# A change to a kernel

A Trainium2 kernel in Tile for eight cores. Each change is traced through the code before it is run; then its result is given, and at the end why.

## The inputs

From the reference program:

~~~python
kernel_name = 'mk_seq_preln_d1_jaxref_r4_a006e2'
~~~

The reference program's inputs, by name, type and shape, before any split over the cores:

~~~text
L0_attn_x: bfloat16 [2, 2048, 256]
L0_attn_wq: bfloat16 [256, 256]
L0_attn_bq: bfloat16 [256]
L0_attn_wk: bfloat16 [256, 256]
L0_attn_bk: bfloat16 [256]
L0_attn_wv: bfloat16 [256, 256]
L0_attn_bv: bfloat16 [256]
L0_attn_wo: bfloat16 [256, 256]
L0_attn_bo: bfloat16 [256]
L0_attn_w3d: bfloat16 [3, 256]
L0_attn_b3d: bfloat16 [3]
L0_ffn_gate_w: bfloat16 [8, 256]
L0_ffn_gate_bias: bfloat16 [8]
L0_ffn_w1: bfloat16 [8, 256, 256]
L0_ffn_w3: bfloat16 [8, 256, 256]
L0_ffn_w2: bfloat16 [8, 256, 256]
L0_ffn_sw1: bfloat16 [512, 256]
L0_ffn_sw3: bfloat16 [512, 256]
L0_ffn_sw2: bfloat16 [256, 512]
~~~

## The kernel

This version passes the check below.

~~~python
from concourse import mybir
import concourse.bass as bass
from concourse.replica_groups import PhysicalAddress, get_dma_mask_from_physical, logical_to_physical_core_id
BF = mybir.dt.bfloat16
F32 = mybir.dt.float32
ACT = mybir.ActivationFunctionType
OP = mybir.AluOpType
AX = mybir.AxisListType
GROUPS = [list(range(8))]
def input_shard_spec():
    return {"L0_attn_x": ("core_a", None, None)}
def kernel(tc, ins, outs):
    nc = tc.nc
    out = outs[0]
    ins = {k: v[tuple(slice(None) for _ in v.shape)] for k, v in ins.items()}
    x = ins["L0_attn_x"][0]
    EN = mybir.EngineType
    with (
        tc.sbuf_pool(name="const", bufs=1) as cp,
        tc.sbuf_pool(name="work", bufs=2) as wk,
        tc.psum_pool(name="pab", bufs=4) as pab,
        tc.psum_pool(name="pacc", bufs=2) as pacc,
        tc.psum_pool(name="pmisc", bufs=2) as pmisc,
        tc.manual_schedule(engines={EN.Activation, EN.DVE, EN.PE, EN.Pool}),
    ):
        def bank(name="bank", dt=F32, shape=None):
            return pab.tile(shape or [128, 512 if dt == F32 else 1024], dt, name=name, tag="bank")
        def acc(name="acc", shape=None):
            return pacc.tile(shape or [128, 512], F32, name=name, tag="acc")
        def misc(dt=F32, shape=None):
            return pmisc.tile(shape or [128, 512 if dt == F32 else 1024], dt, name="misc", tag="misc")
        xk = cp.tile([128, 16, 256], BF, name="xk")
        xv = x.rearrange("(t p) d -> p t d", p=128)
        def load_x(eng, g):
            eng.dma_start(out=xk[:, 4 * g:4 * g + 4, :], in_=xv[:, 4 * g:4 * g + 4, :])
        w3n = cp.tile([3, 256], BF, name="w3n")
        won = cp.tile([128, 2, 256], BF, name="won")
        wvn = cp.tile([128, 2, 256], BF, name="wvn")
        nc.scalar.dma_start(out=w3n[:], in_=ins["L0_attn_w3d"])
        load_x(nc.sync, 0)
        load_x(nc.sync, 1)
        load_x(nc.sync, 2)
        load_x(nc.sync, 3)
        nc.sync.dma_start(out=won[:], in_=ins["L0_attn_wo"].rearrange("(t p) d -> p t d", p=128))
        nc.sync.dma_start(out=wvn[:], in_=ins["L0_attn_wv"].rearrange("(t p) d -> p t d", p=128))
        bob = cp.tile([128, 256], BF, name="bob")
        nc.sync.dma_start(out=bob[:], in_=ins["L0_attn_bo"].partition_broadcast(128))
        bvc = cp.tile([128, 2, 1], BF, name="bvc")
        nc.sync.dma_start(out=bvc[:], in_=ins["L0_attn_bv"].rearrange("(t p o) -> p t o", p=128, o=1))
        gwn = cp.tile([8, 256], BF, name="gwn")
        nc.sync.dma_start(out=gwn[:], in_=ins["L0_ffn_gate_w"])
        gbb = cp.tile([128, 8], BF, name="gbb")
        nc.sync.dma_start(out=gbb[:], in_=ins["L0_ffn_gate_bias"].partition_broadcast(128))
        sw1T = cp.tile([128, 2, 512], BF, name="sw1T")
        sw3T = cp.tile([128, 2, 512], BF, name="sw3T")
        sw2T = cp.tile([128, 4, 256], BF, name="sw2T")
        nc.sync.dma_start_transpose(out=sw1T[:], in_=ins["L0_ffn_sw1"])
        nc.sync.dma_start_transpose(out=sw3T[:], in_=ins["L0_ffn_sw3"])
        nc.sync.dma_start_transpose(out=sw2T[:], in_=ins["L0_ffn_sw2"])
        wT = {}
        for k in ("w1", "w3", "w2"):
            wT[k] = [cp.tile([128, 2, 1024], BF, name=f"{k}T{i}") for i in range(2)]
        for i in range(2):
            for k in ("w1", "w3", "w2"):
                src = ins["L0_ffn_" + k].rearrange("e a b -> (e a) b")
                nc.sync.dma_start_transpose(out=wT[k][i][:], in_=src[i * 1024:(i + 1) * 1024, :])
        ident = cp.tile([128, 128], BF, name="ident")
        nc.gpsimd.memset(ident[:], 0.0)
        nc.gpsimd.affine_select(out=ident[:], in_=ident[:], compare_op=OP.not_equal, fill=1.0,
                                base=0, pattern=[[-1, 128]], channel_multiplier=1)
        eps = cp.tile([128, 1], F32, name="eps")
        nc.vector.memset(eps[:], 1e-5)
        dum = cp.tile([128, 1], F32, name="dum")
        nc.scalar.activation(dum[:], eps[:], ACT.Sqrt)
        ones = cp.tile([128, 1], BF, name="ones")
        nc.vector.memset(ones[:], 1.0)
        KR = cp.tile([128, 16, 18], BF, name="KR")
        QR = cp.tile([128, 16, 18], BF, name="QR")
        nc.vector.memset(KR[:, :, 15:18], 1.0)
        nc.vector.memset(QR[:, :, 12:15], 1.0)
        wp = cp.tile([128, 2, 7], BF, name="wp")
        nc.vector.memset(wp[:, :, 6:7], 1.0)
        mhalf = cp.tile([128, 2], F32, name="mhalf")
        nc.vector.memset(mhalf[:], -0.5)
        c_v = nc.vector.partition_id() % 4
        pid_g = nc.gpsimd.partition_id()
        xq = cp.tile([128, 4, 256], BF, name="xq")
        xqv = x.rearrange("(s r c) d -> r s c d", s=4, r=128, c=4)
        nc.gpsimd.dma_start(out=xq[:].unsqueeze(2), in_=xqv[:, :, bass.ds(pid_g % 4, 1), :])
        xT = cp.tile([128, 2, 2048], BF, name="xT")
        xn = cp.tile([128, 16, 256], BF, name="xn")
        ss = cp.tile([128, 16], F32, name="ss")
        KT = cp.tile([128, 2048], BF, name="KT")
        QT = cp.tile([128, 512], BF, name="QT")
        nc.vector.memset(KT[:], 0.0)
        nc.vector.memset(QT[:], 0.0)
        junk_a = cp.tile([128, 256], BF, name="junk_a")
        junk_v = cp.tile([128, 256], BF, name="junk_v")
        def ss_act(t):
            nc.scalar.activation(junk_a[:], xk[:, t, :], ACT.Square, accum_out=ss[:, t:t + 1])
        def ss_dve(t):
            nc.vector.tensor_tensor_reduce(out=junk_v[:], in0=xk[:, t, :], in1=xk[:, t, :], scale=1.0, scalar=0.0,
                                           op0=OP.mult, op1=OP.add, accum_out=ss[:, t:t + 1])
        def trans_x(g, h):
            px = bank("px", BF) if h else misc(BF)
            for t in range(4):
                nc.tensor.transpose(px[:, t * 128:t * 128 + 128], xk[:, 4 * g + t, h * 128:(h + 1) * 128], ident[:])
            (nc.vector.tensor_copy if h and g < 3 else nc.scalar.copy)(xT[:, h, g * 512:(g + 1) * 512], px[:, 0:512])
        pps = {}
        mr = {}
        def normalise_act(b, t0, t1):
            mean, rstd = mr[b]
            nb = wk.tile([128, 8], F32, name="nb")
            nc.vector.scalar_tensor_tensor(out=nb[:], in0=mean[:], scalar=-1.0, in1=rstd[:], op0=OP.mult, op1=OP.mult)
            for t in range(t0, t1):
                nc.scalar.activation(xn[:, 8 * b + t, :], xk[:, 8 * b + t, :], ACT.Identity, bias=nb[:, t:t + 1], scale=rstd[:, t:t + 1])
        def normalise(b, t0=0):
            mean, rstd = mr[b]
            for t in range(t0, 8):
                nc.vector.tensor_scalar(out=xn[:, 8 * b + t, :], in0=xk[:, 8 * b + t, :], scalar1=mean[:, t:t + 1],
                                        scalar2=rstd[:, t:t + 1], op0=OP.subtract, op1=OP.mult)
                yield
        def ss_pool(t0, n):
            sqp = cp.tile([128, n, 256], F32, name=f"sqp{t0}")
            nc.gpsimd.tensor_tensor(out=sqp[:], in0=xk[:, t0:t0 + n, :], in1=xk[:, t0:t0 + n, :], op=OP.mult)
            for w in (128, 64):
                nc.gpsimd.tensor_tensor(out=sqp[:, :, 0:w], in0=sqp[:, :, 0:w], in1=sqp[:, :, w:2 * w], op=OP.add)
            return lambda: nc.vector.reduce_sum(ss[:, t0:t0 + n], sqp[:, :, 0:64], axis=AX.X)
        def pos(g):
            b = g // 2
            if b not in pps:
                pps[b] = acc("ppos", [128, 8, 7])
            for t in range(4 * g, 4 * g + 4):
                for h in range(2):
                    nc.tensor.matmul(pps[b][:, t - 8 * b, :], lhsT=xT[:, h, t * 128:(t + 1) * 128],
                                     rhs=wp[:, h, :], start=h == 0, stop=h == 1)
        def chain(b):
            T = slice(8 * b, 8 * b + 8)
            pp = pps[b]
            def tl(nm, *sh):
                return wk.tile([128, 8, *sh], F32, name=nm)
            mean, m2, var, std, rstd = tl("mean"), tl("m2"), tl("var"), tl("std"), tl("rstd")
            nc.vector.tensor_scalar(out=mean[:], in0=pp[:, :, 6], scalar1=1.0 / 256, scalar2=None, op0=OP.mult)
            yield
            nc.vector.scalar_tensor_tensor(out=m2[:], in0=mean[:], scalar=256.0, in1=mean[:], op0=OP.mult, op1=OP.mult)
            yield
            nc.vector.tensor_tensor(out=var[:], in0=ss[:, T], in1=m2[:], op=OP.max)
            yield
            nc.vector.tensor_tensor(out=var[:], in0=var[:], in1=m2[:], op=OP.subtract)
            nc.scalar.activation(std[:], var[:], ACT.Sqrt, bias=eps[:], scale=1.0 / 256)
            yield
            yield
            nc.vector.reciprocal(rstd[:], std[:])
            mr[b] = (mean, rstd)
            yield
            P6 = tl("P6", 6)
            nc.vector.tensor_tensor(out=P6[:], in0=pp[:, :, 0:6], in1=rstd[:].unsqueeze(2).to_broadcast([128, 8, 6]), op=OP.mult)
            yield
            nc.vector.tensor_copy(KR[:, T, 0:6], P6[:])
            yield
            nc.vector.tensor_tensor(out=KR[:, T, 6:12], in0=P6[:], in1=KR[:, T, 0:6], op=OP.subtract)
            qv = QR[:, T, 0:12].rearrange("p t (a h i) -> p t a h i", a=2, h=2)
            for h in range(2):
                nc.vector.tensor_scalar(out=qv[:, :, :, h, :], in0=KR[:, T, 6 * h:6 * h + 6].rearrange("p t (a i) -> p t a i", a=2),
                                        scalar1=-2.0, scalar2=None, op0=OP.mult)
            yield
            pt, sq, nn, n2 = tl("pt", 3), tl("sq", 3), tl("nn"), tl("n2")
            nc.vector.tensor_tensor(out=pt[:], in0=KR[:, T, 0:3], in1=KR[:, T, 6:9], op=OP.add)
            yield
            nc.vector.scalar_tensor_tensor(out=sq[:], in0=pt[:], scalar=1.0 + 2.0 ** -19, in1=pt[:], op0=OP.mult, op1=OP.mult)
            yield
            nc.vector.reduce_sum(nn[:], sq[:], axis=AX.X)
            yield
            nc.vector.tensor_copy(KR[:, T, 12], nn[:])
            yield
            nc.vector.tensor_tensor(out=n2[:], in0=nn[:], in1=KR[:, T, 12], op=OP.subtract)
            yield
            nc.vector.tensor_copy(KR[:, T, 13], n2[:])
            yield
            nc.vector.tensor_tensor(out=KR[:, T, 14], in0=n2[:], in1=KR[:, T, 13], op=OP.subtract)
            yield
            nc.vector.tensor_copy(QR[:, T, 15:18], KR[:, T, 12:15])
            yield
        def trans_kq(b):
            pk = [bank("pk", BF) for _ in range(2)]
            for t in range(4):
                nc.tensor.transpose(pk[0][0:18, t * 128:(t + 1) * 128], KR[:, 8 * b + t, :], ident[:])
            if b == 0:
                nc.scalar.copy(KT[0:18, 0:512], pk[0][0:18, 0:512])
            pq = bank("pq")
            for t in range(8):
                nc.tensor.matmul(pq[0:18, t * 32:(t + 1) * 32], lhsT=QR[:, 8 * b + t, :], rhs=sel[:], start=True, stop=True)
            for t in range(4):
                nc.tensor.transpose(pk[1][0:18, t * 128:(t + 1) * 128], KR[:, 8 * b + 4 + t, :], ident[:])
            yield
            nc.vector.tensor_copy(QT[0:18, b * 256:(b + 1) * 256], pq[0:18, 0:256])
            yield
            if b:
                nc.vector.tensor_copy(KT[0:18, 1024:1536], pk[0][0:18, 0:512])
            nc.vector.tensor_copy(KT[0:18, b * 1024 + 512:b * 1024 + 1024], pk[1][0:18, 0:512])
            yield
        def cols(H, kt):
            full = 4 if H == 0 else 12
            if kt < full:
                return kt * 256, 256, H * 256
            return full * 256 + (kt - full) * 128, 128, H * 256 + 128
        NKT = (8, 16)
        NC = (1536, 3584)
        Dm = [cp.tile([128, NC[H]], F32, name=f"D{H}") for H in range(2)]
        Em = [cp.tile([128, NC[H]], BF, name=f"E{H}") for H in range(2)]
        def dist(H, banks=()):
            kt = 0
            banks = list(banks)
            while kt < NKT[H]:
                pg = banks.pop(0)() if banks else bank("pdist")
                o0, n, _ = cols(H, kt)
                for off in range(0, 512, n):
                    _, _, qo = cols(H, kt)
                    nc.tensor.matmul(pg[:, off:off + n], lhsT=KT[:, kt * 128:(kt + 1) * 128],
                                     rhs=QT[:, qo:qo + n], start=True, stop=True)
                    kt += 1
                nc.scalar.activation(Dm[H][:, o0:o0 + 512], pg[:], ACT.Sqrt)
                yield
        woT = cp.tile([128, 2, 256], BF, name="woT")
        gwT = cp.tile([128, 2, 8], BF, name="gwT")
        Wvo = cp.tile([128, 2, 256], BF, name="Wvo")
        bias = cp.tile([128, 256], F32, name="bias")
        xr = cp.tile([128, 4, 256], F32, name="xr")
        def weights_pe():
            pw2 = misc(BF)
            for h in range(2):
                for o in range(2):
                    nc.tensor.transpose(pw2[:, h * 256 + o * 128:h * 256 + (o + 1) * 128],
                                        won[:, o, h * 128:(h + 1) * 128], ident[:])
            for h in range(2):
                nc.tensor.transpose(pw2[:, 512 + h * 8:512 + h * 8 + 8], gwn[:, h * 128:(h + 1) * 128], ident[0:8, 0:8])
            yield
            nc.scalar.copy(woT[:].rearrange("p h o -> p (h o)"), pw2[:, 0:512])
            nc.scalar.copy(gwT[:].rearrange("p h e -> p (h e)"), pw2[:, 512:528])
            yield
        def weights_vo():
            pm = misc()
            for dh in range(2):
                for h in range(2):
                    nc.tensor.matmul(pm[:, dh * 256:(dh + 1) * 256], lhsT=wvn[:, h, dh * 128:(dh + 1) * 128],
                                     rhs=woT[:, h, :], start=h == 0, stop=h == 1)
            yield
            nc.vector.tensor_copy(Wvo[:].rearrange("p h o -> p (h o)"), pm[:])
            yield
        def weights_bias():
            pb = acc("pb")
            for h in range(2):
                nc.tensor.matmul(pb[:, 0:256], lhsT=bvc[:, h, :].to_broadcast([128, 128]), rhs=woT[:, h, :],
                                 start=h == 0, stop=h == 1)
            nc.vector.tensor_tensor(out=bias[:], in0=pb[:, 0:256], in1=bob[:], op=OP.add)
            for h in range(2):
                nc.gpsimd.tensor_tensor(out=xr[:, 2 * h:2 * h + 2, :], in0=xq[:, 2 * h:2 * h + 2, :],
                                        in1=bias[:].unsqueeze(1).to_broadcast([128, 2, 256]), op=OP.add)
        wsum = cp.tile([3, 1], F32, name="wsum")
        nc.vector.reduce_sum(wsum[:], w3n[:], axis=AX.X)
        wmean = cp.tile([3, 1], F32, name="wmean")
        nc.vector.tensor_scalar(out=wmean[:], in0=wsum[:], scalar1=1.0 / 256, scalar2=None, op0=OP.mult)
        w3c = cp.tile([3, 256], BF, name="w3c")
        nc.vector.tensor_scalar(out=w3c[:], in0=w3n[:], scalar1=wmean[:], scalar2=None, op0=OP.subtract)
        sel = cp.tile([128, 32], BF, name="sel")
        nc.vector.tensor_copy(sel[:].unsqueeze(2), ident[:].rearrange("p (r c) -> p r c", c=4)[:, :, bass.ds(c_v, 1)])
        ss_act(0)
        ss_act(1)
        fin6 = ss_pool(6, 2)
        ss_dve(2)
        trans_x(0, 0)
        pw = acc("pw", [128, 2, 4])
        for h in range(2):
            nc.tensor.matmul(pw[:, h, 0:3], lhsT=w3c[:, h * 128:(h + 1) * 128], rhs=ident[0:3, 0:3], start=True, stop=True)
        nc.vector.tensor_copy(wp[:, :, 0:3], pw[:, :, 0:3])
        nc.vector.tensor_copy(wp[:, :, 3:6], pw[:, :, 0:3])
        trans_x(0, 1)
        ss_act(4)
        ss_dve(3)
        trans_x(1, 0)
        trans_x(1, 1)
        ss_act(5)
        fin6()
        ss_fin = ss_pool(12, 4)
        stair = cp.tile([128, 904], BF, name="stair")
        nc.gpsimd.memset(stair[:], 1.0)
        nc.gpsimd.affine_select(out=stair[:], in_=stair[:], compare_op=OP.is_ge, fill=0.0,
                                base=-384, pattern=[[1, 904]], channel_multiplier=-1)
        tie = cp.tile([128, 8], F32, name="tie")
        nc.gpsimd.iota(tie[:], pattern=[[1, 8]], base=0, channel_multiplier=0, allow_small_or_imprecise_dtypes=True)
        mask = cp.tile([128, 4, 128], BF, name="mask")
        for j in range(4):
            nc.gpsimd.tensor_copy(
                mask[:, j, :].unsqueeze(2),
                stair[:, 384 - 128 * j:384 - 128 * j + 512].rearrange("p (r c) -> p r c", c=4)[:, :, bass.ds(pid_g % 4, 1)])
        res = [cp.tile([128, 2, 8, 256], BF, name=f"res{H}") for H in range(2)]
        for H in range(2):
            nc.gpsimd.memset(res[H][:, :, 1:8, :], 0.0)
        pos(0)
        trans_x(2, 0)
        pos(1)
        c0, c1 = chain(0), chain(1)
        for _ in range(4):
            next(c0)
        trans_x(2, 1)
        trans_x(3, 0)
        for _ in range(3):
            next(c0)
        trans_x(3, 1)
        next(c0)
        pos(2)
        pos(3)
        for t in range(8, 12):
            ss_act(t)
        next(c0)
        next(c0)
        for _ in range(2):
            next(c0)
        normalise_act(0, 0, 1)
        next(c1)
        next(c0)
        next(c1)
        for _ in c0:
            pass
        ss_fin()
        wpe, wvo = weights_pe(), weights_vo()
        next(wpe)
        kq0, kq1 = trans_kq(0), trans_kq(1)
        next(kq0)
        next(c1)
        next(kq0)
        next(c1)
        next(kq0)
        next(wpe)
        for _ in dist(0):
            pass
        next(wvo)
        n0 = normalise(0, 1)
        next(c1)
        next(c1)
        for _ in c1:
            next(n0, None)
        gbt = cp.tile([128, 8], F32, name="gbt")
        nc.vector.scalar_tensor_tensor(out=gbt[:], in0=tie[:], scalar=-1e-7, in1=gbb[:], op0=OP.mult, op1=OP.add)
        weights_bias()
        warm = bank("warm")
        for _ in range(4):
            nc.tensor.matmul(warm[:], lhsT=xT[:, 0, 0:128], rhs=xT[:, 0, 0:512], start=True, stop=True)
        next(kq1)
        for _ in n0:
            pass
        x2 = cp.tile([128, 4, 256], F32, name="x2")
        x2T = [cp.tile([128, 2, 256], BF, name=f"x2T{H}") for H in range(2)]
        gates = {}
        def exps(H):
            kt = 0
            while kt < NKT[H]:
                o0, n, _ = cols(H, kt)
                k = 2 if H and kt < 4 else 4
                o1 = o0 + k * n
                nc.scalar.activation(Em[H][:, o0:o1], Dm[H][:, o0:o1], ACT.Exp, scale=-0.25)
                kt += k
        def masks(H, slots=(0, 1)):
            for s in slots:
                o0, n, _ = cols(H, 4 * (2 * H + s))
                v = Em[H][:, o0:o0 + 4 * n].rearrange("p (k n) -> p k n", k=4)[:, :, 0:128]
                nc.vector.tensor_tensor(out=v, in0=v, in1=mask[:], op=OP.mult)
        def attend(H):
            pu = acc("pu")
            pd = misc(F32, [128, 2])
            last = NKT[H] - 1
            for kt in range(NKT[H]):
                o, n, qo = cols(H, kt)
                q0 = qo - H * 256
                for h in range(2):
                    nc.tensor.matmul(pu[:, h * 256 + q0:h * 256 + q0 + n], lhsT=xn[:, kt, h * 128:(h + 1) * 128],
                                     rhs=Em[H][:, o:o + n], start=kt == 0 and h == 0, stop=kt == last and h == 1)
                for s in range(q0 // 128, 2):
                    e0 = o + s * 128 - q0
                    nc.tensor.matmul(pd[:, s:s + 1], lhsT=Em[H][:, e0:e0 + 128], rhs=ones[:],
                                     start=kt == 0 and s == 0, stop=kt == last and s == 1)
                yield
            rden = wk.tile([128, 2], F32, name="rden")
            ub = [wk.tile([128, 2, 128], BF, name=f"ub{s}") for s in range(2)]
            for s in range(2):
                nc.vector.tensor_copy(ub[s][:], pu[:].rearrange("p (h s q) -> p h s q", h=2, s=2)[:, :, s, :])
            nc.vector.reciprocal(rden[:], pd[:])
            yield
            po = [misc(F32, [128, 256]) for _ in range(2)]
            for s in range(2):
                for h in range(2):
                    nc.tensor.matmul(po[s][:], lhsT=ub[s][:, h, :], rhs=Wvo[:, h, :], start=h == 0, stop=h == 1)
            yield
            st2 = wk.tile([128, 2, 6], F32, name="st2")
            mv = wk.tile([128, 2, 2], F32, name="mv")
            for s in range(2):
                nc.vector.scalar_tensor_tensor(out=x2[:, 2 * H + s, :], in0=po[s][:],
                                               scalar=rden[:, s:s + 1], in1=xr[:, 2 * H + s, :], op0=OP.mult, op1=OP.add)
                yield
            for s in range(2):
                nc.vector.bn_stats(out=st2[:, s, :], in_=x2[:, 2 * H + s, :])
                yield
            for s in range(2):
                nc.vector.bn_aggr(out=mv[:, s, :], in_=st2[:, s, :])
            yield
            r2 = wk.tile([128, 2], F32, name="r2")
            ve = wk.tile([128, 2], F32, name="ve")
            nc.vector.tensor_scalar(out=ve[:], in0=mv[:, :, 1], scalar1=1e-5, scalar2=None, op0=OP.add)
            nc.gpsimd.tensor_tensor(out=r2[:], in0=ve[:], in1=mhalf[:], op=OP.pow)
            yield
            x2n = wk.tile([128, 2, 256], BF, name="x2n")
            for s in range(2):
                nc.vector.tensor_scalar(out=x2n[:, s, :], in0=x2[:, 2 * H + s, :], scalar1=mv[:, s, 0:1],
                                        scalar2=r2[:, s:s + 1], op0=OP.subtract, op1=OP.mult)
                yield
            pt2 = misc(BF)
            for h in range(2):
                for s in range(2):
                    nc.tensor.transpose(pt2[:, h * 256 + s * 128:h * 256 + s * 128 + 128],
                                        x2n[:, s, h * 128:(h + 1) * 128], ident[:])
            (nc.scalar.copy if H else nc.vector.tensor_copy)(x2T[H][:].rearrange("p h q -> p (h q)"), pt2[:, 0:512])
            yield
            pl = misc(F32, [128, 2, 8])
            for s in range(2):
                for h in range(2):
                    nc.tensor.matmul(pl[:, s, :], lhsT=x2T[H][:, h, s * 128:(s + 1) * 128], rhs=gwT[:, h, :],
                                     start=h == 0, stop=h == 1)
            def t28(nm, dt=F32):
                return wk.tile([128, 2, 8], dt, name=nm)
            def bc(v):
                return v.unsqueeze(2).to_broadcast([128, 2, 8])
            yield
            mx = wk.tile([128, 2], F32, name="mx")
            nc.vector.reduce_max(mx[:], pl[:], axis=AX.X)
            yield
            lg, si, dd, ex, sc, sb, m8 = (t28(nm) for nm in ("lg", "si", "dd", "ex", "sc", "sb", "m8"))
            gt = t28("gt")
            nc.vector.scalar_tensor_tensor(out=lg[:], in0=pl[:], scalar=-1.0, in1=bc(mx[:]), op0=OP.add, op1=OP.subtract)
            nc.scalar.activation(si[:], lg[:], ACT.Silu)
            yield
            nc.vector.tensor_tensor(out=dd[:], in0=lg[:], in1=si[:], op=OP.subtract)
            yield
            nc.vector.reciprocal(dd[:], dd[:])
            yield
            nc.vector.tensor_tensor(out=ex[:], in0=si[:], in1=dd[:], op=OP.mult)
            yield
            sm = wk.tile([128, 2], F32, name="sm")
            rs = wk.tile([128, 2], F32, name="rs")
            nc.vector.reduce_sum(sm[:], ex[:], axis=AX.X)
            yield
            for s in range(2):
                nc.vector.scalar_tensor_tensor(out=sb[:, s, :], in0=gbt[:], scalar=sm[:, s:s + 1], in1=ex[:, s, :],
                                               op0=OP.mult, op1=OP.add)
            nc.vector.reciprocal(rs[:], sm[:])
            yield
            for s in range(2):
                nc.vector.max(out=m8[:, s, :], in_=sb[:, s, :])
            nc.vector.tensor_tensor(out=sc[:], in0=ex[:], in1=bc(rs[:]), op=OP.mult)
            yield
            for s in range(2):
                nc.vector.scalar_tensor_tensor(out=gt[:, s, :], in0=sb[:, s, :], scalar=m8[:, s, 1:2], in1=sc[:, s, :],
                                               op0=OP.is_ge, op1=OP.mult)
            gates[H] = gt
            yield
        ov = out.rearrange("b (s r c) d -> b s r (c d)", s=4, r=128, c=4)
        def store(H, s, engines):
            for b in range(2):
                engines[b].dma_start(out=ov[b, 2 * H + s],
                                     in_=res[H][:, s, 4 * b:4 * b + 4, :].rearrange("p c d -> p (c d)"))
        def send(cc, H, slots):
            for arm in tc.SwitchCoreId([EN.Pool], n=128):
                rank = arm.logical % 8
                root = arm.logical - rank
                phys = [logical_to_physical_core_id(root + r, arm.node_id_4) for r in range(8)]
                masks_ = [get_dma_mask_from_physical(phys[r], phys[0]) for r in range(8)]
                to = PhysicalAddress.from_phys(phys[0], node_id=arm.node_id_4)
                if not rank and H == 0:
                    cc.wait_entry_barrier(synchronizes=[])
                for s in slots:
                    if rank:
                        cc.remote_dma(res[H][:, s, rank, :], res[H][:, s, 0, :], remote_sem=cc.sems[2 * H + s],
                                      pid=to.pnc, routing_id=to.rid, dma_engine_mask=masks_[rank])
                    else:
                        cc.wait_inc(cc.sems[2 * H + s], sum(m.bit_count() for m in masks_[1:]), acquire=[res[H][:, s, 1:8, :]])
        def ffn(H, s0, ns, lag, pool, merge, order):
            py = {}
            hs, ab_ = {}, {}
            lead = order[0] == 0
            yd = cp.tile([128, ns, 256], F32, name=f"yd{H}{s0}")
            yp = cp.tile([128, ns, 256], F32, name=f"yp{H}{s0}")
            nq = 128 * ns
            Q = slice(s0 * 128, s0 * 128 + nq)
            xs = x2[:, 2 * H + s0:2 * H + s0 + ns, :]
            final = res[H][:, s0:s0 + ns, 0, :]
            def up(r):
                ab = [bank("pa"), bank("pb")]
                e = order[r]
                for which in range(2):
                    for it in range(2):
                        for kh in range(2):
                            if e < 0:
                                w = (sw1T, sw3T)[which][:, kh, (2 * (e + 2) + it) * 128:(2 * (e + 2) + it + 1) * 128]
                            else:
                                w = wT[("w1", "w3")[which]][e // 4][:, kh, (e % 4) * 256 + it * 128:(e % 4) * 256 + it * 128 + 128]
                            nc.tensor.matmul(ab[which][:, it * nq:(it + 1) * nq], lhsT=w, rhs=x2T[H][:, kh, Q],
                                             start=kh == 0, stop=kh == 1)
                ab_[r] = ab
            def act(r):
                ab = ab_.pop(r)
                n = 2 * nq
                s_ = wk.tile([128, 512], BF, name="sil", bufs=3)
                nc.scalar.activation(s_[:, 0:n], ab[0][:, 0:n], ACT.Silu)
                h_ = wk.tile([128, 512], BF, name="hh", bufs=4)
                hs[r] = h_
                nc.vector.tensor_tensor(out=h_[:, 0:n], in0=s_[:, 0:n], in1=ab[1][:, 0:n], op=OP.mult)
                yield
            def down(r):
                h_ = hs.pop(r)
                e = order[r]
                py[e] = py.pop(-2) if e == -1 else acc("py")
                for it in range(2):
                    for tt in range(ns):
                        if e < 0:
                            w = sw2T[:, 2 * (e + 2) + it, :]
                        else:
                            w = wT["w2"][e // 4][:, it, (e % 4) * 256:(e % 4 + 1) * 256]
                        nc.tensor.matmul(py[e][:, tt * 256:(tt + 1) * 256], lhsT=h_[:, it * nq + tt * 128:it * nq + tt * 128 + 128],
                                         rhs=w, start=e != -1 and it == 0 and tt == 0, stop=e != -2 and it == 1 and tt == ns - 1)
            def collect(r):
                e = order[r]
                if e == -2:
                    return
                p = py.pop(e)
                g = gates[H]
                if e == -1:
                    nc.vector.tensor_tensor(out=final if r == 9 else yd[:], in0=p[:, 0:256 * ns].rearrange("p (s d) -> p s d", s=ns),
                                            in1=yd[:] if r == 9 else xs, op=OP.add)
                elif e in pool:
                    z = yp if e == pool[0] and not lead else wk.tile([128, ns, 256], F32, name=f"z{ns}")
                    for tt in range(ns):
                        nc.scalar.activation(z[:, tt, :], p[:, tt * 256:(tt + 1) * 256], ACT.Copy, scale=g[:, s0 + tt, e:e + 1])
                    if lead or e != pool[0]:
                        nc.gpsimd.tensor_tensor(out=yp[:], in0=xs if e == pool[0] else yp[:], in1=z[:], op=OP.add)
                    if r == 9:
                        nc.gpsimd.tensor_tensor(out=final, in0=yd[:], in1=yp[:], op=OP.add)
                else:
                    for tt in range(ns):
                        nc.vector.scalar_tensor_tensor(out=final[:, tt, :] if r == 9 else yd[:, tt, :], in0=p[:, tt * 256:(tt + 1) * 256],
                                                       scalar=g[:, s0 + tt, e:e + 1], in1=yp[:, tt, :] if lead and e == len(pool) else yd[:, tt, :],
                                                       op0=OP.mult, op1=OP.add)
                if e == merge:
                    nc.vector.tensor_tensor(out=yd[:], in0=yd[:], in1=yp[:], op=OP.add)
            up(0)
            yield
            yield from act(0)
            for r in range(1, 10):
                up(r)
                yield
                if r >= lag:
                    down(r - lag)
                yield
                yield from act(r)
                if r >= lag:
                    collect(r - lag)
                yield
            for r in range(10 - lag, 10):
                down(r)
                yield
                collect(r)
                yield
        def go(g, n=1):
            for _ in range(n):
                next(g, None)
        exps(0)
        masks(0, (0,))
        aA, aB = attend(0), attend(1)
        go(aA, 2)
        next(kq1)
        masks(0, (1,))
        for _ in kq1:
            pass
        d1 = dist(1, [lambda: bank("pdist")] * 4 + [acc])
        n1 = normalise(1)
        fA = ffn(0, 0, 2, 2, (0, 2, 4, 5, 6, 7), None, (-2, -1, *range(8)))
        f2 = ffn(1, 0, 1, 2, (1, 3), 5, (-2, -1, *range(8)))
        f3 = ffn(1, 1, 1, 2, (0,), None, (*range(8), -2, -1))
        go(d1, 1)
        go(aA, 1)
        go(d1, 1)
        go(aA, 1)
        go(d1, 1)
        go(wvo)
        go(n1, 2)
        go(aA, 2)
        go(d1, 1)
        go(aA, 2)
        go(d1, 3)
        for _ in d1:
            raise AssertionError
        exps(1)
        go(n1, 2)
        go(aA)
        go(aA)
        warm = bank("warm")
        for _ in range(9):
            nc.tensor.matmul(warm[:], lhsT=xT[:, 0, 0:128], rhs=xT[:, 0, 0:512], start=True, stop=True)
        go(aA, 6)
        go(n1, 3)
        go(aB, 4)
        go(aA, 2)
        go(aA)
        masks(1, (0,))
        go(aB, 2)
        go(aA)
        go(fA)
        go(aB, 2)
        go(aA, 2)
        go(n1)
        masks(1, (1,))
        go(aB, 2)
        go(aA, 3)
        go(fA, 2)
        go(aA, 4)
        go(aB, 4)
        go(fA, 3)
        go(aB, 2)
        go(fA, 2)
        go(aB)
        go(fA, 2)
        go(fA, 2)
        go(aB)
        go(fA, 2)
        go(aB, 2)
        go(fA, 3)
        go(aB, 2)
        go(fA)
        go(aB, 2)
        go(fA, 4)
        go(fA, 3)
        go(aB, 2)
        go(fA)
        go(fA, 3)
        go(aB)
        go(fA)
        go(fA)
        go(aB, 3)
        go(fA, 2)
        go(aB, 2)
        go(fA)
        go(fA, 3)
        go(aB, 2)
        go(fA)
        go(f2)
        go(fA)
        go(f2)
        go(aB)
        go(f2)
        go(fA, 2)
        go(f2, 2)
        go(aB, 2)
        go(f2)
        go(f2, 4)
        go(fA)
        go(f2, 4)
        with tc.collective(replica_groups=GROUPS, shared_outs=[res[0][:], res[1][:]], sems=4) as cc:
            send(cc, 0, (0, 1))
            for s in range(2):
                store(0, s, (nc.sync, nc.sync))
            for _ in aB:
                raise AssertionError
            go(f2, 24)
            go(f3)
            go(f2)
            go(f3)
            go(f2)
            go(f3)
            go(f2)
            go(f3, 3)
            go(f2)
            send(cc, 1, (0,))
            store(1, 0, (nc.sync, nc.sync))
            for _ in f3:
                pass
            nc.sync.dma_start(out=ov[0, 3][:, 0:256], in_=res[1][:, 1, 0, :])
            send(cc, 1, (1,))
            nc.sync.dma_start(out=ov[1, 3], in_=res[1][:, 1, 4:8, :].rearrange("p c d -> p (c d)"))
            nc.scalar.dma_start(out=ov[0, 3][:, 256:1024], in_=res[1][:, 1, 1:4, :].rearrange("p c d -> p (c d)"))
~~~

## The check

Each version is built for the chip and then run in the instruction-level simulator with its race detector on. The run must end, and the outputs must be finite and agree with the reference within bounds. A version can fail by a data race, a semaphore race, a deadlock, NaN or inf, wrong values, a read of memory that it has not written, or a refusal by the build. The simulator fills memory that was never written with NaN and refuses most reads of bytes that still belong to an earlier tile. Tile gives a tile its slot at its first write; tiles of one tag take their slots in the order in which the code first writes them, while other ready work may be reordered; a deadlock over slots is found when the kernel is built.

## Change 1, to the kernel above

~~~diff
--- before.py
+++ after.py
@@ -80,6 +80,9 @@
         nc.vector.memset(QR[:, :, 12:15], 1.0)
         wp = cp.tile([128, 2, 7], BF, name="wp")
         nc.vector.memset(wp[:, :, 6:7], 1.0)
+        onef = cp.tile([128, 1], F32, name="onef")
+        nc.vector.memset(onef[:], 1.0)
+        esum = cp.tile([128, 256], F32, name="esum")
         mhalf = cp.tile([128, 2], F32, name="mhalf")
         nc.vector.memset(mhalf[:], -0.5)
         c_v = nc.vector.partition_id() % 4
@@ -375,7 +378,12 @@
                 for h in range(2):
                     nc.tensor.matmul(pu[:, h * 256 + q0:h * 256 + q0 + n], lhsT=xn[:, kt, h * 128:(h + 1) * 128],
                                      rhs=Em[H][:, o:o + n], start=kt == 0 and h == 0, stop=kt == last and h == 1)
-                for s in range(q0 // 128, 2):
+                if H:
+                    if kt == 1:
+                        nc.gpsimd.tensor_tensor(out=esum[:], in0=Em[H][:, 0:256], in1=Em[H][:, 256:512], op=OP.add)
+                    elif kt > 1:
+                        nc.gpsimd.tensor_tensor(out=esum[:, q0:256], in0=esum[:, q0:256], in1=Em[H][:, o:o + n], op=OP.add)
+                for s in range(q0 // 128, 0 if H else 2):
                     e0 = o + s * 128 - q0
                     nc.tensor.matmul(pd[:, s:s + 1], lhsT=Em[H][:, e0:e0 + 128], rhs=ones[:],
                                      start=kt == 0 and s == 0, stop=kt == last and s == 1)
@@ -384,13 +392,18 @@
             ub = [wk.tile([128, 2, 128], BF, name=f"ub{s}") for s in range(2)]
             for s in range(2):
                 nc.vector.tensor_copy(ub[s][:], pu[:].rearrange("p (h s q) -> p h s q", h=2, s=2)[:, :, s, :])
-            nc.vector.reciprocal(rden[:], pd[:])
+            if not H:
+                nc.vector.reciprocal(rden[:], pd[:])
             yield
             po = [misc(F32, [128, 256]) for _ in range(2)]
             for s in range(2):
                 for h in range(2):
                     nc.tensor.matmul(po[s][:], lhsT=ub[s][:, h, :], rhs=Wvo[:, h, :], start=h == 0, stop=h == 1)
             yield
+            if H:
+                for s in range(2):
+                    nc.tensor.matmul(pd[:, s:s + 1], lhsT=esum[:, s * 128:(s + 1) * 128], rhs=onef[:], start=s == 0, stop=s == 1)
+                nc.vector.reciprocal(rden[:], pd[:])
             st2 = wk.tile([128, 2, 6], F32, name="st2")
             mv = wk.tile([128, 2, 2], F32, name="mv")
             for s in range(2):
~~~

### Trace

1. The diff, in order.
 - Hunk 1 adds `onef` [128,1] F32, memset to 1.0 on VectorE, and `esum` [128,256] F32 with no initialiser. Both are in the `const` pool, about 1 KiB per partition.
 - Hunk 2 is in `attend`, for `H` = 1. It adds GpSimd adds over `Em[1]` into `esum`, and the range `range(q0 // 128, 0 if H else 2)` empties the loop of `pd` matmuls.
 - Hunk 3 guards the first `nc.vector.reciprocal(rden[:], pd[:])` with `if not H`.
 - Hunk 4 adds, for `H` = 1 and after the `po` step's `yield`, two F32 matmuls of `esum` against `onef` into `pd`, then the reciprocal. `pd` and `po` both come from `misc`, that is pool `pmisc`, tag "misc", `bufs=2`.

2. Is `esum` fully written before it is read? At `kt` = 0 nothing is issued. At `kt` = 1, `esum[:]` gets `Em[1][:, 0:256] + Em[1][:, 256:512]`. `cols(1, 0)` gives (0, 256, 256) and `cols(1, 1)` gives (256, 256, 256), so those are key tiles 0 and 1 over all 256 queries. The first access to `esum` is thus a write of all 256 columns, and the missing memset does no harm.

3. Are the later adds indexed correctly?
 - A middle trip, `kt` = 8: o = 2048, n = 256, qo = 256, q0 = 0. The add covers `esum[:, 0:256]` and `Em[1][:, 2048:2304]`, with equal shapes.
 - `kt` = 12: o = 3072, n = 128, qo = 384, q0 = 128. The add covers `esum[:, 128:256]` and 128 columns of `Em[1]`.
 - The last trip, `kt` = 15: o = 12*256 + 3*128 = 3456, ending at 3584, which is `NC[1]`.
 The sums match what the old per-slot matmuls accumulated: slot 0 over key tiles 0 to 11, slot 1 over 0 to 15.

4. Are the causal masks applied before the adds that need them? `masks(1, (0,))` covers `cols(1, 8)`, columns 2048 on, key tiles 8 to 11. `masks(1, (1,))` covers tiles 12 to 15. The `aB` steps run 4, then `masks(1, (0,))`, then 2 and 2 (tiles 4 to 7), then `masks(1, (1,))`, then tiles 8 on. Both masks precede the tiles they touch, and Tile tracks the read after write on `Em[1]`. The successive in-place adds on `esum` are dependencies Tile tracks too.

5. Are the new operands legal? The GpSimd adds use SBUF only; the Trainium skill's PSUM page bars that engine from PSUM alone. The new matmul takes lhsT `esum[:, s*128:(s+1)*128]` [128,128] F32 and rhs `onef` [128,1] F32, writing `pd[:, s:s+1]`, [128,1] F32 in PSUM. Both operands are F32, contraction is over 128 partitions, and M = 128 matches the output's partitions. `onef` is written by its memset near the start.

6. Do the flags on `pd` work? For s = 0 `start` is true and `stop` false; for s = 1 `start` is false and `stop` true. The Trainium skill's PSUM page states that a `first_mm` matmul clears the written-bits of its bank over the quadrants it writes, and that a matmul without it overwrites where a bit is clear. Column 1's bit is cleared by the s = 0 matmul, so the s = 1 matmul overwrites. The two values would be correct, provided `pd` has a bank.

7. When does `pd` of `H` = 1 get that bank? Before the change its first write was the `kt` = 0 matmul, so it held a "misc" slot before either `po`. The emptied loop removes all of those writes. The call `pd = misc(F32, [128, 2])` still stands at the top, but a slot is given at the first write, which is now the matmul in hunk 4. The order of first writes in `attend(1)` becomes `po[0]`, `po[1]`, `pd`.

8. How many slots does "misc" have? `tc.psum_pool(name="pmisc", bufs=2)` gives two, each padded to a bank. The three pools hold 4 + 2 + 2 = 8 banks, so all eight are accounted for.

9. Who else uses the tag at that time? `aA` has 8 tile steps followed by 21 further yields, 29 in all. The `go(aA, ...)` calls before `aB` reaches its `po` step total 8 + 1 + 1 + 6 + 2 + 1 + 1 + 2 + 3 + 4 = 29, so `attend(0)` has issued everything, its last misc tile being `pl`. `trans_x`, `weights_pe` and `weights_vo` are finished too. `aB` reaches 16 tile steps, then the `ub` step, then the `po` step. Both slots can therefore come free, and they go to `po[0]` and `po[1]`, written by the loop `nc.tensor.matmul(po[s][:], ...)`.

10. When does either `po` slot come free? The only reader of `po[s]` is `nc.vector.scalar_tensor_tensor(out=x2[:, 2 * H + s, :], in0=po[s][:], scalar=rden[:, s:s + 1], ...)`. A slot is released once its tile's accessors are done, so `po[0]` waits for the s = 0 instruction and `po[1]` for the s = 1 instruction.

11. What do those two need? Both take `rden` as scalar. For `H` = 1 the only writer of `rden` is the moved `nc.vector.reciprocal(rden[:], pd[:])`, which reads `pd`. `pd` is written by the new matmuls, which need a "misc" slot. Can another tile give one back? Both slots belong to `po[0]` and `po[1]`, and no third exists.

12. Closing the loop: `pd` write → release of a `po` → `scalar_tensor_tensor` → `rden` → reciprocal → `pd` write. In the old order `pd` held one slot and `po[0]` the other; the reciprocal in the `ub` step freed `pd` for `po[1]`, and no instruction before that waited on `po[1]`. Could reordering open the cycle? First writes within one tag keep code order, and PE is under `manual_schedule` in any case, so `pd` cannot overtake `po`.

13. For `H` = 0 the guards keep the old code: the matmul range is (q0 // 128, 2) and the reciprocal stays in the `ub` step. That half is unaffected.

14. Weighing: `esum` sums, masks, accumulation flags and operand kinds all hold. The fault is the late first write of `pd` into a two-slot tag whose slots are both held by tiles whose release depends on `pd`. It does not depend on timing, and the build should meet it when it allocates slots, before any value is computed. The forecast is a slot deadlock.

Verdict before the run: it deadlocks (chance of passing: 3 in 100).

### Result

The version deadlocked.

~~~text
concourse.bass_interp.DeadlockException: Deadlock detected!
Tile misc_591 (needed by I-761, InstMatmult from kernel.py::405) is waiting for a slot of tag 'misc' (without tag= or offset=, a tile's tag is its name) of pool 'pmisc' (bufs=2); all of that tag's slots are held by misc_750, misc_751.
If the tiles on a line above must be live at the same time, raise bufs= for their tag or give some of them another tag.
Core 0, ins I-762, InstMatmult from kernel.py::405 deadlocked waiting for instruction I-761, InstMatmult from kernel.py::405 to start in instruction I-762
Core 0, ins I-763, InstReciprocal from kernel.py::406 deadlocked waiting for instruction I-761, InstMatmult from kernel.py::405 to complete in instruction I-763
Core 0, ins I-763, InstReciprocal from kernel.py::406 deadlocked waiting for instruction I-762, InstMatmult from kernel.py::405 to complete in instruction I-763
Core 0, ins I-766, InstTensorScalarPtr from kernel.py::410 deadlocked waiting for instruction I-763, InstReciprocal from kernel.py::406 to complete in instruction I-766
Core 0, ins I-767, InstTensorScalarPtr from kernel.py::410 deadlocked waiting for instruction I-763, InstReciprocal from kernel.py::406 to complete in instruction I-767
Core 0, ins I-767, InstTensorScalarPtr from kernel.py::410 deadlocked waiting for instruction I-766, InstTensorScalarPtr from kernel.py::410 to start in instruction I-767
Core 0, ins I-770, InstMatmult from kernel.py::518 deadlocked waiting for instruction I-762, InstMatmult from kernel.py::405 to start in instruction I-770
Core 0, ins I-771, InstMatmult from kernel.py::518 deadlocked waiting for instruction I-770, InstMatmult from kernel.py::518 to start in instruction I-771
Core 0, ins I-772, InstMatmult from kernel.py::518 deadlocked waiting for instruction I-771, InstMatmult from kernel.py::518 to start in instruction I-772
Core 0, ins I-773, InstMatmult from kernel.py::518 deadlocked waiting for instruction I-772, InstMa
~~~

## Trying a fix

Steps 7 to 12 found it: misc_591 is the `pd` of `attend(1)`, needed by I-761, and misc_750 and misc_751 are `po[0]` and `po[1]`. I-763 is the reciprocal; I-766 and I-767 are the readers that would release them. `pd` must be written and read before `po[1]` needs its slot.

~~~diff
--- before.py
+++ after.py
@@ -393,16 +393,14 @@
             for s in range(2):
                 nc.vector.tensor_copy(ub[s][:], pu[:].rearrange("p (h s q) -> p h s q", h=2, s=2)[:, :, s, :])
-            if not H:
-                nc.vector.reciprocal(rden[:], pd[:])
-            yield
-            po = [misc(F32, [128, 256]) for _ in range(2)]
-            for s in range(2):
-                for h in range(2):
-                    nc.tensor.matmul(po[s][:], lhsT=ub[s][:, h, :], rhs=Wvo[:, h, :], start=h == 0, stop=h == 1)
-            yield
             if H:
                 for s in range(2):
                     nc.tensor.matmul(pd[:, s:s + 1], lhsT=esum[:, s * 128:(s + 1) * 128], rhs=onef[:], start=s == 0, stop=s == 1)
-                nc.vector.reciprocal(rden[:], pd[:])
+            nc.vector.reciprocal(rden[:], pd[:])
+            yield
+            po = [misc(F32, [128, 256]) for _ in range(2)]
+            for s in range(2):
+                for h in range(2):
+                    nc.tensor.matmul(po[s][:], lhsT=ub[s][:, h, :], rhs=Wvo[:, h, :], start=h == 0, stop=h == 1)
+            yield
             st2 = wk.tile([128, 2, 6], F32, name="st2")
             mv = wk.tile([128, 2, 2], F32, name="mv")
~~~

`pd` now takes its slot before `po[0]`, and the reciprocal releases it for `po[1]`, needing neither `po`. The misc tiles of `attend(0)` have all been issued by then and their readers do not depend on `pd`. All 15 adds into `esum` are issued earlier, so the sums are complete. The pool still needs two banks. The remaining risk is a fault that the deadlock hid, such as a refusal of the F32 matmul; the traced shapes and flags make that unlikely. Chance of passing: 90 in 100.

The patched version passed the check.

The run confirms that the slot cycle is gone and the outputs agree; the patched version was not run on a chip. The patch cures the fault and keeps the `esum` adds. It gives up one overlap: the `po` matmuls now queue on PE behind matmuls that wait for the last Pool add. The cause's "must be written and read before `po[1]` needs its slot" is too strong: the message also names another tag as a way out, which was not tried.

## Why change 1 failed

The rule that decides the case is stated with the check: a tile takes its slot at its first write, and tiles of one tag are first written in code order. Before the change, the `kt` = 0 matmul gave `pd` its slot early, and its reciprocal stood before the `po` matmuls and waited on neither `po` tile, so the slot could come free for `po[1]`.

On a chip. The build stops while the instructions are being ordered, so no program exists and nothing reaches a chip.

The trace in hindsight. The forecast of a slot deadlock was right, and steps 7 to 12 decided it. The recounts hold: 8 + 21 = 29 steps of `attend(0)`, the `go(aA, ...)` calls quoted in step 9 sum to 29, and `cols(1, 15)` ends at 3584. The order of masks and `aB` steps in step 4 holds as well. Step 1 miscounts the diff, which has three hunks: what it calls hunks 3 and 4, and step 7 calls hunk 4, are both parts of the third. The lines meant are clear, and the forecast does not turn on their number.

The first result settles the slot cycle. The pass of the patched version, which keeps the adds and the two F32 matmuls, supports the sums, masks and flags of steps 2 to 6 in the simulator.

To carry over. When a change delays a tile's first write, list the tiles of its tag first written before it, and check that enough of them can be released without the value the delayed tile produces.
